# A change to a kernel

A Trainium2 kernel in Tile. Each change is traced through the code before it is run; then its result is given, and at the end why.

## The inputs

From the reference program:

~~~python
kernel_name = 'mk_sandwich_d1_jaxref_r8_07be8e'
~~~

The reference program's inputs, by name, type and shape:

~~~text
L0_attn_hidden_states: float32 [8, 512, 128]
L0_attn_Wq: float32 [256, 128]
L0_attn_Wk: float32 [256, 128]
L0_attn_Wv: float32 [1024, 128]
L0_attn_Wo: float32 [128, 1024]
L0_attn_g_weight: float32 [64]
L0_ffn_Wqkv: float32 [6, 128, 3072]
L0_ffn_q_scale: float32 [6, 64]
L0_ffn_k_scale: float32 [6, 64]
L0_ffn_Wo: float32 [6, 1024, 128]
L0_ffn_ln_g: float32 [6, 128]
L0_ffn_ln_b: float32 [6, 128]
L0_ffn_W1: float32 [6, 128, 682]
L0_ffn_b1: float32 [6, 682]
L0_ffn_W2: float32 [6, 341, 128]
L0_ffn_b2: float32 [6, 128]
~~~

## The kernel

This version passes the check below.

~~~python
from contextlib import ExitStack
import concourse.bass as bass
import concourse.tile as tile
from concourse import mybir
from concourse._compat import with_exitstack
from concourse.masks import make_identity
F32 = mybir.dt.float32
BF16 = mybir.dt.bfloat16
AF = mybir.ActivationFunctionType
ALU = mybir.AluOpType
AX = mybir.AxisListType
PSUM = bass.MemoryType.PSUM
P = 128
DM = 128
H = 16
FD = 16
HD = 64
W = 32
NEG = -(2.0**100)
EPS = 1e-5
FILL = 16
IN_STEP = 55
@with_exitstack
def sandwich_kernel(ctx: ExitStack, tc: tile.TileContext, ins: dict, out: bass.AP):
    nc = tc.nc
    x_d = ins["L0_attn_hidden_states"]
    B, N, _ = x_d.shape
    NB = N // P
    assert B >= 2
    DEPTH = ins["L0_ffn_Wqkv"].shape[0]
    INNER = H * HD
    DI = ins["L0_ffn_W2"].shape[1]
    CH = [(c, min(P, DI - c)) for c in range(0, DI, P)]
    NCH = len(CH)
    const = ctx.enter_context(tc.tile_pool(name="const", bufs=1))
    ident = const.tile([P, P], F32, tag="ident", name="ident")
    make_identity(nc, ident)
    identb = const.tile([P, P], BF16, tag="identb", name="identb")
    nc.vector.tensor_copy(identb, ident)
    eps = const.tile([P, 1], F32, tag="eps", name="eps")
    nc.vector.memset(eps, EPS)
    dram = ctx.enter_context(tc.tile_pool(name="dram", bufs=1, space=bass.MemoryType.DRAM))
    x1 = [dram.tile([P, NB, DM], F32, tag=f"x1_{b}", name=f"x1_{b}") for b in range(B)]
    state = [const.tile([P, N + 1], F32, tag=f"state_{b}", name=f"state_{b}") for b in range(B)]
    for b in range(B):
        nc.vector.memset(state[b][HD:P, 0:1], 0.0)
    NV = 3 * DEPTH + 2 * NCH * DEPTH
    vec = const.tile([P, NV + 1], F32, tag="vec", name="vec")
    g_c, b_c, b2_c = (vec[:, i * DEPTH : (i + 1) * DEPTH] for i in range(3))
    b1_c = vec[:, 3 * DEPTH : NV].rearrange("p (c l) -> p c l", l=DEPTH)
    gw = vec[:, NV : NV + 1]
    mask = const.tile([P, 2 * W], BF16, tag="mask", name="mask")
    mask0 = const.tile([P, 2 * W], BF16, tag="mask0", name="mask0")
    each = const.tile([2 * W, P], BF16, tag="each", name="each")
    for a in range(2):
        for w in range(4):
            nc.vector.tensor_copy(
                each[W * a : W * (a + 1), W * w : W * (w + 1)], ident[W * a : W * (a + 1), W * a : W * (a + 1)]
            )
    def transposed(ps, src, rows, cols):
        nc.tensor.transpose(ps[:cols, :rows], src, ident[:rows, :rows])
    tables, exps, divisions, copies = [], [], [], []
    def log_and_exp(behind):
        ld = nc.scalar.preload_act_table_set("natural_log_exp_and_others")
        if behind is not None:
            issue_behind(ld, behind)
        tables.append(ld)
    def gelu_only():
        ld = nc.scalar.preload_act_table_set("gelu_and_others")
        issue_behind(ld, exps[-1])
        tables.append(ld)
    def issue_behind(later, earlier):
        tc.add_manual_dep(
            later.ins, earlier.ins.name,
            mybir.DependencyInfo(mybir.DependencyClass.NoSync, mybir.DependencyReason.DATA),
            reason="order on an engine",
        )
    def inverse_root(dst, src, bias=0.0):
        ln = nc.scalar.activation(dst, src, AF.Ln, bias=bias)
        issue_behind(ln, tables[-1])
        exps.append(nc.scalar.activation(dst, dst, AF.Exp, scale=-0.5))
    def layer_norm(pool, dst, src, nb, by_log=False):
        st = pool.tile([P, nb, 6], F32, tag="ln_st", name="ln_st")
        mv = pool.tile([P, nb, 2], F32, tag="ln_mv", name="ln_mv")
        rs = pool.tile([P, nb], F32, tag="ln_rs", name="ln_rs")
        for j in range(nb):
            nc.vector.bn_stats(st[:, j, :], src[:, j, :])
        for j in range(nb):
            nc.vector.bn_aggr(mv[:, j, :], st[:, j, :])
        if by_log:
            inverse_root(rs, mv[:, :, 1], eps)
        else:
            nc.vector.tensor_scalar(rs, mv[:, :, 1], EPS, None, ALU.add)
            nc.scalar.activation(rs, rs, AF.Sqrt)
            nc.vector.reciprocal(rs, rs)
        for j in range(nb):
            nc.vector.tensor_scalar(
                dst[:, j, :], src[:, j, :], mv[:, j, 0:1], rs[:, j : j + 1], ALU.subtract, ALU.mult
            )
    psum = ctx.enter_context(tc.tile_pool(name="psum", bufs=2, space=PSUM))
    wl = ctx.enter_context(tc.tile_pool(name="wl", bufs=2))
    f2 = ctx.enter_context(tc.tile_pool(name="f2", bufs=2))
    f3 = ctx.enter_context(tc.tile_pool(name="f3", bufs=3))
    f1 = ctx.enter_context(tc.tile_pool(name="f1", bufs=1))
    HF = HD // 2
    NP = H // 2
    NQ = H // 4
    xin = {}
    def load_x(b):
        t = f2.tile([P, NP, W + P], F32, tag="kT", name=f"xin_{b}")
        xin[b] = t.rearrange("p a b -> p (a b)")[:, : NB * DM].rearrange("p (n d) -> p n d", d=DM)
        nc.sync.dma_start(xin[b], x_d[b].rearrange("(n p) d -> p n d", p=P))
    tw = wl.tile([P, 3, 2, 512], F32, tag="wqkv", name="tw")
    a_w = ins["attn_w"].rearrange("p (t s c) -> p t s c", t=3, s=2)
    nc.sync.dma_start(tw[:, 0], a_w[:, 0])
    load_x(0)
    nc.sync.dma_start(tw[:, 1], a_w[:, 1])
    nc.sync.dma_start(tw[:, 2], a_w[:, 2])
    nc.sync.dma_start(vec, ins["vectors"])
    wqk = tw[:, 0]
    wvT = tw[:, 1].rearrange("p s c -> p (s c)")
    woT = tw[:, 2].rearrange("p s (c d) -> p (s c) d", d=DM)
    keep = const.tile([P, P], F32, tag="keep", name="keep")
    nc.gpsimd.memset(keep, 1.0)
    nc.gpsimd.affine_select(
        out=keep, in_=keep, compare_op=ALU.is_ge, fill=0.0, base=0, pattern=[[1, P]], channel_multiplier=-1,
    )
    same = const.tile([P, P], F32, tag="same", name="same")
    nc.vector.memset(same, 0.0)
    for a in range(2):
        nc.vector.memset(same[HD * a : HD * (a + 1), HD * a : HD * (a + 1)], 1.0)
    eps4 = const.tile([P, 1], F32, tag="eps4", name="eps4")
    nc.vector.memset(eps4, 4.0 * EPS)
    t = f3.tile([P, 2, 512], F32, tag="v0", name="tri")
    tri = t.rearrange("p a b -> p (a b)")[:, : 2 * P].rearrange("p (a b) -> p a b", b=P)
    nc.gpsimd.memset(tri, 0.0)
    nc.gpsimd.affine_select(
        out=tri[:, 0, :], in_=tri[:, 0, :], compare_op=ALU.is_ge, fill=NEG,
        base=0, pattern=[[1, P]], channel_multiplier=-1,
    )
    nc.gpsimd.affine_select(
        out=tri[:, 1, :], in_=tri[:, 1, :], compare_op=ALU.is_ge, fill=NEG,
        base=0, pattern=[[-1, P]], channel_multiplier=1,
    )
    for qd in range(4):
        r = slice(qd * W, (qd + 1) * W)
        nc.vector.tensor_copy(mask[r].rearrange("p (s j) -> p s j", s=2), tri[r, :, r])
    nc.vector.tensor_copy(mask0, mask)
    nc.vector.memset(mask0[0:W, 0:W], NEG)
    NG = NQ * B
    bt = [dict() for _ in range(B)]
    gr = [dict() for _ in range(NG)]
    def norm_in(b):
        if b + 1 < B:
            load_x(b + 1)
        bt[b]["xl"] = xl = f1.tile([P, NB, DM], F32, tag="xn", name=f"xl_{b}")
        layer_norm(f2, xl, xin.pop(b), NB, by_log=True)
    def in_by_features(b):
        xl = bt[b].pop("xl")
        ps = psum.tile([P, NB, P], F32, tag="tr", name="tr")
        for j in range(NB):
            transposed(ps[:, j, :], xl[:, j, :], P, P)
        bt[b]["xlT"] = xlT = f2.tile([P, N], F32, tag="ge", name=f"xlT_{b}")
        nc.scalar.copy(xlT, ps.rearrange("p a b -> p (a b)"))
        cb = f2.tile([P, NB], F32, tag="cb", name=f"cb_{b}")
        nc.vector.memset(cb[:, 0:1], 0.0)
        nc.vector.tensor_reduce(cb[:, 1:NB], ps[:, : NB - 1, :], AX.X, ALU.add)
        for j in range(2, NB):
            nc.vector.tensor_tensor(cb[:, j : j + 1], cb[:, j : j + 1], cb[:, j - 1 : j], ALU.add)
        bt[b]["cb"] = cb
    def sums_before(b):
        ps = psum.tile([P, NP, NB], F32, tag="tr", name="vs")
        for c in range(NP):
            nc.tensor.matmul(ps[:, c, :], wvT[:, c * P : (c + 1) * P], bt[b]["cb"], start=True, stop=True)
        bt[b]["vs"] = vs = f2.tile([P, NP, NB], F32, tag="vs", name=f"vs_{b}")
        nc.vector.tensor_copy(vs, ps)
    def project_qk(G):
        b, g = divmod(G, NQ)
        gr[G]["qk"] = qk = f2.tile([P, 2, N], F32, tag="pe", name=f"tqk_{G}")
        for s in range(2):
            ps = psum.tile([P, N], F32, tag="tr", name="qk")
            nc.tensor.matmul(ps, wqk[:, s, g * P : (g + 1) * P], bt[b]["xlT"], start=True, stop=True)
            nc.scalar.copy(qk[:, s], ps)
    def project_v(G):
        b, g = divmod(G, NQ)
        gr[G]["v"] = v = f3.tile([P, NB, 4 * HD], F32, tag="v0", name=f"tv_{G}")
        for j0 in range(0, NB, 2):
            ps = psum.tile([P, 2, 4 * HD], F32, tag="tr", name="vv")
            for j in range(2):
                nc.tensor.matmul(
                    ps[:, j], bt[b]["xlT"][:, (j0 + j) * P : (j0 + j + 1) * P],
                    wvT[:, g * 4 * HD : (g + 1) * 4 * HD], start=True, stop=True,
                )
            nc.vector.tensor_copy(v[:, j0 : j0 + 2], ps)
    STEPS = [[0], [1], [2, 3]]
    steps = [(G, s) for G in range(NG) for s in range(len(STEPS))]
    def squares(k):
        G, s = steps[k]
        qk = gr[G]["qk"]
        sc = [psum.tile([P, 2, N], F32, tag="mm", name="sc") for _ in range(2)]
        at_, places = 0, []
        for m in STEPS[s]:
            n = N - m * P
            for h in range(4):
                r = slice(32 * h, 32 * h + 32)
                nc.tensor.matmul(
                    sc[h // 2][:, h % 2, at_ : at_ + n],
                    qk[r, 1, m * P : (m + 1) * P], qk[r, 0, m * P :], start=True, stop=True,
                    skip_group_check=True,
                )
            places.append((m, at_, n))
            at_ += n
        am = f2.tile([P, 4, 512], F32, tag=("qk", "v2")[k % 2], name="am")
        for i in range(2):
            nc.scalar.activation(
                am[:, 2 * i : 2 * i + 2, :at_], sc[i][:, :, :at_], AF.Square, bias=1.0, scale=0.25
            )
        for m, o, n in places:
            nc.vector.scalar_tensor_tensor(
                am[:, :, o : o + P], am[:, :, o : o + P], 1.0,
                keep.unsqueeze(1).to_broadcast([P, 4, P]), ALU.add, ALU.mult,
            )
        gr[G]["am", s] = am, places
    def weigh(k):
        G, s = steps[k]
        b, g = divmod(G, NQ)
        if s == 0:
            gr[G]["y"] = psum.tile([P, 2, N], F32, tag="s", name="y", bufs=1)
        y, v = gr[G]["y"], gr[G]["v"]
        am, places = gr[G].pop(("am", s))
        for m, o, n in places:
            for h in range(4):
                r = slice(HD * (h % 2), HD * (h % 2 + 1))
                nc.tensor.matmul(
                    y[r, h // 2, m * P :], v[:, m, h * HD : (h + 1) * HD], am[:, h, o : o + n],
                    start=(m == 0), stop=(m == NB - 1), skip_group_check=True,
                )
        if s == len(STEPS) - 1:
            yT = f2.tile([P, 2, NB, P], F32, tag="sq", name="yT")
            with tc.high_priority():
                for i in range(2):
                    nc.vector.tensor_tensor(
                        yT[:, i], y[:, i].rearrange("p (n m) -> p n m", m=P),
                        bt[b]["vs"][:, 2 * g + i, :].unsqueeze(2).to_broadcast([P, NB, P]), ALU.add,
                    )
            ysq = f2.tile([P, 2, N], F32, tag="t1", name="ysq")
            nc.scalar.activation(ysq, yT.rearrange("p a n m -> p a (n m)"), AF.Square)
            gr[G]["yT"], gr[G]["ysq"] = yT, ysq
    def head_norm(G):
        yT, ysq = gr[G].pop("yT"), gr[G].pop("ysq")
        rs = f2.tile([P, 2, N], F32, tag="t2", name="rs")
        for i in range(2):
            ps = psum.tile([P, N], F32, tag="tr", name="ms")
            nc.tensor.matmul(ps, same, ysq[:, i], start=True, stop=True)
            ln = nc.scalar.activation(rs[:, i], ps, AF.Ln, bias=eps4, scale=1.0 / HD)
            issue_behind(ln, tables[-1])
        exps.append(nc.scalar.activation(rs, rs, AF.Exp, scale=-0.5))
        gr[G]["yn"] = yn = f1.tile([P, 2, N], F32, tag=("qT", "pT", "on", "oT")[G % NQ], name="yn")
        nc.vector.scalar_tensor_tensor(
            yn.rearrange("p a n -> p (a n)"), yT.rearrange("p a n m -> p (a n m)"), gw,
            rs.rearrange("p a n -> p (a n)"), ALU.mult, ALU.mult,
        )
    def attn_out(b):
        po = psum.tile([P, NB, DM], F32, tag="tr", name="po")
        for nb in range(NB):
            for c in range(NP):
                nc.tensor.matmul(
                    po[:, nb, :], gr[NQ * b + c // 2]["yn"][:, c % 2, nb * P : (nb + 1) * P], woT[:, c, :],
                    start=(c == 0), stop=(c == NP - 1),
                )
        xr = f1.tile([P, NB, DM], F32, tag="xr", name="xr")
        nc.sync.dma_start(xr, x_d[b].rearrange("(n p) d -> p n d", p=P))
        t = f1.tile([P, NCH, N], F32, tag="gT", name="ao")
        ao = t[:, 0].rearrange("p (n d) -> p n d", d=DM)
        layer_norm(f2, ao, po, NB, by_log=True)
        nc.gpsimd.tensor_tensor(xr, xr, ao, ALU.add)
        nc.sync.dma_start(x1[b], xr)
        t = f1.tile([P, N], F32, tag="xnT", name="xs")
        bt[b]["xs"] = xs = t.rearrange("p (n d) -> p n d", d=DM)
        layer_norm(f2, xs, xr, NB, by_log=True)
    def to_state(b):
        xs = bt[b].pop("xs")
        ps = psum.tile([P, NB, P], F32, tag="tr", name="tr")
        for j in range(NB):
            transposed(ps[:, j, :], xs[:, j, :], P, P)
        pf = ps.rearrange("p a b -> p (a b)")
        for a in range(2):
            r = slice(HD * a, HD * (a + 1))
            nc.vector.tensor_copy(state[b][r, a : N + a], pf[r])
    def slot(k):
        G, ph = divmod(k, len(STEPS))
        b, g = divmod(G, NQ)
        if k < len(steps):
            squares(k)
        if ph == 0 and 0 <= G - 2 < NG:
            head_norm(G - 2)
        if ph == 1 and G + 1 < NG:
            project_qk(G + 1)
        if ph == 2 and G + 1 < NG:
            project_v(G + 1)
        if g == 0 and ph == 1 and b + 1 < B:
            norm_in(b + 1)
        if g == 1 and ph == 0 and b + 1 < B:
            in_by_features(b + 1)
        if g == 1 and ph == 1 and b + 1 < B:
            sums_before(b + 1)
        if g == 1 and ph == 2 and b >= 1 and k < len(steps):
            attn_out(b - 1)
        if g == 2 and ph == 2 and b >= 1 and k < len(steps):
            to_state(b - 1)
        if 0 <= k - 2 < len(steps):
            weigh(k - 2)
    rot = const.tile([P, 4, NB, HD], F32, tag="rot", name="rot")
    nc.sync.dma_start(rot, ins["rotary"].rearrange("k (n p) d -> p k n d", p=P))
    qks = const.tile([P, 2, DEPTH, HD], F32, tag="qks", name="qks")
    for s, nm in enumerate(("q_scale", "k_scale")):
        nc.sync.dma_start(
            qks[:, s].rearrange("p l d -> p (l d)"),
            ins[f"L0_ffn_{nm}"].rearrange("l d -> (l d)").partition_broadcast(P),
        )
    def load_layer(l):
        wqkv = wl.tile([P, 3, 2, 512], F32, tag="wqkv", name=f"wqkv_{l}")
        nc.sync.dma_start(
            wqkv, ins["L0_ffn_Wqkv"][l].rearrange("p (t s c) -> p t s c", t=3, s=2)
        )
        wo = wl.tile([P, NP, DM], F32, tag="wo", name=f"wo_{l}")
        nc.sync.dma_start(wo, ins["L0_ffn_Wo"][l].rearrange("(c p) d -> p c d", p=P))
        w1 = wl.tile([P, 2 * DI], F32, tag="w1", name=f"w1_{l}")
        nc.sync.dma_start(w1, ins["L0_ffn_W1"][l])
        w2 = wl.tile([P, NCH, DM], F32, tag="w2", name=f"w2_{l}")
        for c, (c0, cn) in enumerate(CH):
            nc.sync.dma_start(w2[:cn, c, :], ins["L0_ffn_W2"][l, c0 : c0 + cn, :])
        tab = wl.tile([P, 4, NB, HD], F32, tag="tab", name=f"tab_{l}")
        for s in range(2):
            sc = qks[:, s, l, :]
            nc.gpsimd.tensor_tensor(
                tab[:, 2 * s], rot[:, 2 * s], sc.unsqueeze(1).to_broadcast([P, NB, HD]), ALU.mult
            )
            for a, o in ((0, HF), (HF, 0)):
                nc.gpsimd.tensor_tensor(
                    tab[:, 2 * s + 1, :, a : a + HF],
                    rot[:, 2 * s + 1, :, a : a + HF],
                    sc[:, o : o + HF].unsqueeze(1).to_broadcast([P, NB, HF]),
                    ALU.mult,
                )
        return dict(wqkv=wqkv, wo=wo, w1=w1, w2=w2, tab=tab)
    def proj(u, s):
        L, b, j = u["L"], u["b"], u["j"]
        wqkv, tab = L["wqkv"], L["tab"]
        lhs = state[b][:, j * P : (j + 1) * P]
        if s == 0:
            u["ss"] = f2.tile([P, 2, H], F32, tag="ss", name="ss")
            u["qk"] = f2.tile([P, 2, H, 2, HF], F32, tag="qk", name="qk")
        ss, qk = u["ss"], u["qk"]
        ps = psum.tile([P, 2, H, HF], F32, tag="mm", name="mm")
        for a in range(2):
            nc.tensor.matmul(
                ps[:, a].rearrange("p h d -> p (h d)"), lhs, wqkv[:, s, a, :], start=True, stop=True
            )
        sq = f2.tile([P, H, 2, HF], F32, tag="sq", name="sq")
        t1 = f2.tile([P, 2, H, HF], F32, tag="t1", name="t1")
        t2 = f2.tile([P, 2, H, HF], F32, tag="t2", name="t2")
        def turned(a):
            nc.vector.tensor_tensor(
                t2[:, a], ps[:, 1 - a],
                tab[:, 2 * s + 1, j, HF * a : HF * (a + 1)].unsqueeze(1).to_broadcast([P, H, HF]),
                ALU.mult,
            )
        def straight():
            nc.vector.tensor_tensor(
                t1, ps,
                tab[:, 2 * s, j, :].rearrange("p (a d) -> p a d", a=2).unsqueeze(2)
                .to_broadcast([P, 2, H, HF]),
                ALU.mult,
            )
        def squared(a):
            nc.scalar.activation(sq[:, :, a, :], ps[:, a], AF.Square)
        turned(0)
        turned(1)
        straight()
        squared(0)
        squared(1)
        u["sq", s] = sq
        nc.gpsimd.tensor_tensor(qk[:, s].rearrange("p h a d -> p a h d"), t1, t2, ALU.add)
    def sum_squares(u, s):
        su = nc.vector.tensor_reduce(
            u["ss"][:, s], u["sq", s].rearrange("p h a d -> p h (a d)"), AX.X, ALU.add
        )
        if divisions:
            issue_behind(su, divisions[-1])
    def unit_length(u):
        ss, qk = u["ss"], u["qk"]
        inverse_root(ss, ss)
        nc.gpsimd.tensor_scalar(ss, ss, 1e12, None, ALU.min)
        for i in range(2):
            t = qk[:, i].rearrange("p h a d -> p h (a d)")
            nc.gpsimd.tensor_tensor(
                t, t, ss[:, i, :].unsqueeze(2).to_broadcast([P, H, HD]), ALU.mult
            )
    def values(u):
        L, b, j = u["L"], u["b"], u["j"]
        lhs = state[b][:, j * P : (j + 1) * P]
        v0 = f3.tile([P, 2, 512], F32, tag="v0", name="v0")
        ps = psum.tile([P, 2, 512], F32, tag="mm", name="mm")
        for p in range(2):
            nc.tensor.matmul(ps[:, p, :], lhs, L["wqkv"][:, 2, p, :], start=True, stop=True)
        u["v0"], u["v0ps"] = v0, ps
    def spread(u):
        j, v0 = u["j"], u["v0"]
        cp = nc.scalar.copy(v0, u.pop("v0ps"))
        if copies:
            issue_behind(cp, copies[-1])
        v2 = f2.tile([P, 4, 512], F32, tag="v2", name="v2")
        for p in range(2):
            if j == 0:
                nc.gpsimd.memset(v2[HD * p : HD * p + W, 0, :], 0.0)
            else:
                nc.sync.dma_start(v2[HD * p : HD * p + W, 0, :], u["B"]["v0"][P - W : P, p, :])
            nc.sync.dma_start(v2[HD * p + W : HD * (p + 1), 0, :], v0[0:W, p, :])
            for w in range(1, 4):
                nc.sync.dma_start(
                    v2[HD * p : HD * (p + 1), w, :], v0[W * (w - 1) : W * (w + 1), p, :]
                )
        u["B"]["v0"] = v0
        u["v2"] = v2
    def by_features(u, c):
        j, qk, B_ = u["j"], u["qk"], u["B"]
        if c == 0:
            u["qT"] = f1.tile([P, NP, P], F32, tag="qT", name="qT")
            if j == 0:
                B_["kT"] = f2.tile([P, NP, W + P], F32, tag="kT", name="kT")
                nc.gpsimd.memset(B_["kT"][:, :, :W], 0.0)
            u["kT"] = B_["kT"]
        for s in range(2):
            ps = psum.tile([P, 4, P], F32, tag="tr", name="tr")
            for i in range(4):
                h0 = 2 * (c + i)
                transposed(ps[:, i, :], qk[:, s, h0 : h0 + 2].rearrange("p h a d -> p (h a d)"), P, P)
            dst = u["qT"][:, c : c + 4, :] if s == 0 else u["kT"][:, c : c + 4, W:]
            with tc.high_priority():
                copies.append(nc.scalar.copy(dst, ps))
        if c == NP - 4 and j < NB - 1:
            B_["kT"] = f2.tile([P, NP, W + P], F32, tag="kT", name="kT")
            nc.gpsimd.tensor_copy(B_["kT"][:, :, :W], u["kT"][:, :, P:])
    def scores(u):
        qT, kT = u["qT"], u["kT"]
        sp = psum.tile([P, 2, NP, 2 * W], F32, tag="s", name="sp", bufs=1)
        for p in range(2):
            r = slice(W * p, W * (p + 1))
            lhs, mk = (identb, mask0) if u["j"] == 0 else (each[r], mask[r])
            nc.tensor.matmul(
                sp[:, p], lhs, mk.unsqueeze(1).to_broadcast([lhs.shape[0], NP, 2 * W]),
                start=True, stop=False, skip_group_check=True,
            )
        for pair in range(NP):
            for w in range(4):
                for p in range(2):
                    nc.tensor.matmul(
                        sp[W * w : W * (w + 1), p, pair, :],
                        qT[HD * p : HD * (p + 1), pair, W * w : W * (w + 1)],
                        kT[HD * p : HD * (p + 1), pair, W * w : W * (w + 2)],
                        start=False, stop=True, skip_group_check=True,
                    )
        mx = f2.tile([P, 2, NP], F32, tag="mx", name="mx")
        with tc.high_priority():
            nc.vector.tensor_reduce(mx, sp, AX.X, ALU.max, negate=True)
        pe = f2.tile([P, NP, 2, 2 * W], F32, tag="pe", name="pe")
        for pair in range(NP):
            for p in range(2):
                ex = nc.scalar.activation(
                    pe[:, pair, p, :], sp[:, p, pair, :], AF.Exp, bias=mx[:, p, pair : pair + 1]
                )
                issue_behind(ex, tables[-1])
        exps.append(ex)
        su = f2.tile([P, NP, 2], F32, tag="su", name="su")
        nc.vector.tensor_reduce(su, pe, AX.X, ALU.add)
        nc.vector.reciprocal(su, su)
        u["pe"], u["su"] = pe, su
    def by_keys(u):
        pe = u["pe"]
        u["pT"] = pT = f1.tile([P, NP, P], F32, tag="pT", name="pT")
        for c in range(0, NP, 4):
            ps = psum.tile([P, 4, P], F32, tag="tr", name="tr")
            for i in range(4):
                transposed(ps[:, i, :], pe[:, c + i].rearrange("p a k -> p (a k)"), P, P)
            with tc.high_priority():
                nc.scalar.copy(pT[:, c : c + 4, :], ps)
    def weigh_values(u):
        v2, pT, su = u["v2"], u["pT"], u["su"]
        po = psum.tile([P, 2, NP, HD], F32, tag="s", name="po", bufs=1)
        for pair in range(NP):
            for w in range(4):
                for p in range(2):
                    r = slice(HD * p, HD * (p + 1))
                    nc.tensor.matmul(
                        po[W * w : W * (w + 1), p, pair, :],
                        pT[r, pair, W * w : W * (w + 1)],
                        v2[r, w, HD * pair : HD * (pair + 1)],
                        start=True, stop=True,
                    )
        u["on"] = on = f1.tile([P, NP, 2, HD], F32, tag="on", name="on")
        with tc.high_priority():
            dv = nc.vector.tensor_tensor(
                on.rearrange("t c p d -> t p c d"), po,
                su.rearrange("t c p -> t p c").unsqueeze(3).to_broadcast([P, 2, NP, HD]), ALU.mult,
            )
        divisions.append(dv)
    def out_by_features(u):
        on = u["on"]
        u["oT"] = oT = f1.tile([P, NP, P], F32, tag="oT", name="oT")
        for c in range(0, NP, 4):
            ps = psum.tile([P, 4, P], F32, tag="tr", name="tr")
            for i in range(4):
                transposed(ps[:, i, :], on[:, c + i].rearrange("p a d -> p (a d)"), P, P)
            with tc.high_priority():
                nc.scalar.copy(oT[:, c : c + 4, :], ps)
    def out_project(u):
        L, b, j, oT = u["L"], u["b"], u["j"], u["oT"]
        py = psum.tile([P, P], F32, tag="tr", name="py")
        for c in range(NP):
            nc.tensor.matmul(py, L["wo"][:, c, :], oT[:, c, :], start=(c == 0), stop=(c == NP - 1))
        for a in range(2):
            r = slice(HD * a, HD * (a + 1))
            sl = state[b][r, j * P + a : (j + 1) * P + a]
            with tc.high_priority():
                nc.vector.tensor_tensor(sl, py[r], sl, ALU.add)
    def feed_norm(u):
        b = u["b"]
        ps = psum.tile([P, NB, P], F32, tag="mm", name="nx")
        for j in range(NB):
            transposed(ps[:, j, :], state[b][:, j * P : (j + 1) * P], P, P)
        u["xn"] = xn = f1.tile([P, NB, DM], F32, tag="xn", name="xn")
        layer_norm(f2, xn, ps, NB, by_log=True)
    def feed_hidden(u, c):
        L, l, xnT, gT = u["L"], u["l"], u["xnT"], u["gT"]
        w1 = L["w1"]
        c0, cn = CH[c]
        pg = psum.tile([P, 2, N], F32, tag="mm", name="mm")
        nc.tensor.matmul(pg[:cn, 0], w1[:, DI + c0 : DI + c0 + cn], xnT, start=True, stop=True)
        nc.tensor.addr_align(FILL)
        nc.tensor.matmul(pg[:cn, 1], w1[:, c0 : c0 + cn], xnT, start=True, stop=True)
        if c < NCH - 1:
            nc.tensor.addr_align(FILL)
        ge = f2.tile([P, N], F32, tag="ge", name="ge")
        gelu = nc.scalar.activation(ge[:cn], pg[:cn, 0], AF.Gelu, bias=b1_c[:cn, NCH + c, l : l + 1])
        with tc.high_priority():
            nc.vector.scalar_tensor_tensor(
                gT[:cn, c, :], pg[:cn, 1], b1_c[:cn, c, l : l + 1], ge[:cn], ALU.add, ALU.mult
            )
        issue_behind(gelu, tables[-1])
        if c == NCH - 1:
            log_and_exp(gelu)
    def feed_first(u):
        l, xn = u["l"], u["xn"]
        ps = psum.tile([P, NB, P], F32, tag="tr", name="tr")
        for j in range(NB):
            transposed(ps[:, j, :], xn[:, j, :], P, P)
        u["xnT"] = xnT = f1.tile([P, N], F32, tag="xnT", name="xnT")
        with tc.high_priority():
            nc.vector.tensor_scalar(
                xnT, ps.rearrange("p a b -> p (a b)"), g_c[:, l : l + 1], b_c[:, l : l + 1], ALU.mult, ALU.add
            )
    def feed_middle(u):
        u["gT"] = f1.tile([P, NCH, N], F32, tag="gT", name="gT")
        for c in range(NCH):
            feed_hidden(u, c)
    def feed_last(u):
        L, l, b, gT = u["L"], u["l"], u["b"], u["gT"]
        py = psum.tile([P, N], F32, tag="mm", name="py")
        for c, (c0, cn) in enumerate(CH):
            nc.tensor.matmul(
                py, L["w2"][:cn, c, :], gT[:cn, c, :], start=(c == 0), stop=(c == NCH - 1)
            )
        last = l == DEPTH - 1
        if last:
            fs = f1.tile([P, N], F32, tag="xnT", name="fs")
        for a in range(2):
            r = slice(HD * a, HD * (a + 1))
            sl = state[b][r, a : N + a]
            nc.vector.scalar_tensor_tensor(
                fs[r] if last else sl, py[r], b2_c[r, l : l + 1], sl, ALU.add, ALU.add
            )
        if last:
            ps = psum.tile([P, NB, P], F32, tag="tr", name="tr")
            for j in range(NB):
                transposed(ps[:, j, :], fs[:, j * P : (j + 1) * P], P, P)
            fo = f1.tile([P, NB, DM], F32, tag="xn", name="fo")
            layer_norm(f2, fo, ps, NB, by_log=True)
            xr = f1.tile([P, NB, DM], F32, tag="xr", name="xr")
            nc.sync.dma_start(xr, x1[b])
            nc.gpsimd.tensor_tensor(fo, fo, xr, ALU.add)
            nc.sync.dma_start(out[b].rearrange("(n p) d -> p n d", p=P), fo)
    log_and_exp(None)
    units = []
    for l in range(DEPTH):
        for b in range(B):
            whole = {}
            units += [dict(l=l, b=b, j=j, B=whole) for j in range(NB)]
    layers = {}
    def at(t, lag, step, *args, ends=False):
        if 0 <= t - lag < len(units) and (not ends or units[t - lag]["j"] == NB - 1):
            step(units[t - lag], *args)
    with tc.manual_schedule(engines={mybir.EngineType.PE}):
        norm_in(0)
        in_by_features(0)
        project_qk(0)
        project_v(0)
        sums_before(0)
        layers[0] = load_layer(0)
        for k in range(len(steps) + 2):
            slot(k)
        for t in range(len(units) + 7):
            if t < len(units):
                u = units[t]
                if u["l"] not in layers:
                    layers[u["l"]] = load_layer(u["l"])
                u["L"] = layers[u["l"]]
            gelus = 0 <= t - 5 < len(units) and units[t - 5]["j"] == NB - 1
            if gelus:
                gelu_only()
            at(t, 0, proj, 0)
            at(t, 3, out_project)
            at(t, 0, proj, 1)
            if t % NB == 1 and NB < t <= len(units) - NB * (B - 1):
                nc.tensor.addr_align(128, offset=IN_STEP)
            at(t, 2, by_keys)
            if t == 0:
                head_norm(NG - 1)
            at(t, 1, by_features, 0)
            at(t, 2, weigh_values)
            at(t, 0, values)
            if t == 1:
                attn_out(B - 1)
            if t == 3:
                to_state(B - 1)
            at(t, 0, sum_squares, 0)
            at(t, 0, sum_squares, 1)
            if not gelus:
                at(t, 0, unit_length)
            at(t, 1, by_features, 4)
            at(t, 0, spread)
            at(t, 3, feed_norm, ends=True)
            at(t, 4, feed_first, ends=True)
            at(t, 5, feed_middle, ends=True)
            if gelus:
                at(t, 0, unit_length)
            at(t, 6, feed_last, ends=True)
            at(t, 1, scores)
            at(t, 2, out_by_features)
def _rotary(n):
    import numpy as np
    f = np.float32
    half = np.arange(0, HD, 2, dtype=f)
    inv_freq = f(1.0) / f(10000.0) ** (half / f(HD))
    t = np.arange(n, dtype=f)
    ang = t[:, None] * inv_freq[None, :]
    base = (half + f(0.4 * HD)) / f(1.4 * HD)
    power = (t - f(n // 2)) / f(W // 2)
    scale = base[None, :] ** power[:, None]
    scale = np.concatenate([scale, scale], -1)
    cos = np.concatenate([np.cos(ang), np.cos(ang)], -1)
    sin = np.concatenate([-np.sin(ang), np.sin(ang)], -1)
    inv = f(1.0) / scale
    return np.stack([f(8.0) * cos * scale, f(8.0) * sin * scale, cos * inv, sin * inv]).astype(f)
def _vectors(given):
    import numpy as np
    cols = [given[f"L0_ffn_{nm}"].T for nm in ("ln_g", "ln_b", "b2")]
    b1 = given["L0_ffn_b1"]
    di = b1.shape[1] // 2
    for s in range(2):
        for c in range(0, di, P):
            n = min(P, di - c)
            part = np.zeros((P, b1.shape[0]), np.float32)
            part[:n] = b1[:, s * di + c : s * di + c + n].T
            cols.append(part)
    cols.append(np.tile(given["L0_attn_g_weight"], 2)[:, None])
    return np.ascontiguousarray(np.concatenate(cols, 1))
def _attn_weights(given):
    import numpy as np
    parts = []
    for nm in ("Wq", "Wk"):
        w = given[f"L0_attn_{nm}"].reshape(H, FD, DM)
        parts.append(np.pad(w, ((0, 0), (0, FD), (0, 0))).reshape(2 * FD * H, DM).T)
    parts.append(given["L0_attn_Wv"].T)
    parts.append(given["L0_attn_Wo"].T.reshape(H // 2, P, DM).transpose(1, 0, 2).reshape(P, H // 2 * DM))
    return np.ascontiguousarray(np.concatenate(parts, 1))
_INS = [
    "L0_attn_hidden_states", "L0_attn_Wq", "L0_attn_Wk", "L0_attn_Wv", "L0_attn_Wo", "L0_attn_g_weight",
    "L0_ffn_Wqkv", "L0_ffn_q_scale", "L0_ffn_k_scale", "L0_ffn_Wo", "L0_ffn_ln_g", "L0_ffn_ln_b",
    "L0_ffn_W1", "L0_ffn_b1", "L0_ffn_W2", "L0_ffn_b2",
]
def kernel(**inputs):
    import numpy as np
    import concourse.bacc as bacc
    from concourse.bass_utils import run_bass_kernel_spmd
    nc = bacc.Bacc("TRN2", target_bir_lowering=False, num_devices=1)
    given = {name: np.ascontiguousarray(inputs[name]) for name in _INS}
    w = given["L0_ffn_Wqkv"]
    d, m, _ = w.shape
    w = w.reshape(d, m, 3, H * HD)
    wq = w[:, :, :2].reshape(d, m, 2, H, 2, HD // 2).transpose(0, 1, 2, 4, 3, 5).reshape(d, m, 2, H * HD)
    wv = w[:, :, 2:].reshape(d, m, 1, H // 2, 2, HD).transpose(0, 1, 2, 4, 3, 5).reshape(d, m, 1, H * HD)
    given["L0_ffn_Wqkv"] = np.ascontiguousarray(np.concatenate([wq, wv], 2).reshape(d, m, 3 * H * HD))
    given["rotary"] = _rotary(given["L0_attn_hidden_states"].shape[1])
    given["vectors"] = _vectors(given)
    given["attn_w"] = _attn_weights(given)
    for nm in ("attn_Wq", "attn_Wk", "attn_Wv", "attn_Wo", "attn_g_weight",
               "ffn_ln_g", "ffn_ln_b", "ffn_b1", "ffn_b2"):
        del given[f"L0_{nm}"]
    arrays, aps = {}, {}
    for name, a in given.items():
        arrays[f"in_{name}_dram"] = a
        aps[name] = nc.dram_tensor(
            f"in_{name}_dram", a.shape, mybir.dt.from_np(a.dtype), kind="ExternalInput"
        ).ap()
    shape = given["L0_attn_hidden_states"].shape
    out = nc.dram_tensor("out_0_dram", shape, F32, kind="ExternalOutput").ap()
    with tile.TileContext(nc) as tc:
        sandwich_kernel(tc, aps, out)
    r = run_bass_kernel_spmd(nc, [arrays], core_ids=[0])
    return r.results[0]["out_0_dram"]
~~~

## The check

Each version is built for the chip and then run in the instruction-level simulator with its race detector on. The run must end, and the outputs must be finite and agree with the reference within bounds. A version can fail by a data race, a semaphore race, a deadlock, NaN or inf, wrong values, a read of memory that it has not written, or a refusal by the build. The simulator fills memory that was never written with NaN and refuses most reads of bytes that still belong to an earlier tile. Tile gives a tile its slot at its first write; tiles of one tag take their slots in the order in which the code first writes them, while other ready work may be reordered; a deadlock over slots is found when the kernel is built. The race detector takes semaphore waits and drains, with what follows from them, as order. Queue order serves between TensorE's matmuls and transposes, except in the row-tile case below; on another engine it does not order a compute instruction's write after an earlier compute instruction's read, whatever the distance. It also counts as data races, when nothing orders them, two engines on one PSUM bank and 32-partition quadrant, reads included; two matmuls from different row tiles of one tiling mode into one bank and quadrant; and two Pool instructions in which different Q7 cores both read or both write the same 16 partitions, the cores being counted from each operand's start partition. A wait on an engine's compute instruction covers its earlier compute instructions. Most reads of SBUF or PSUM bytes last written under another tensor's name are refused, padding included.

## Change 1, to the kernel above

~~~diff
--- before.py
+++ after.py
@@ -59,7 +59,7 @@
             )
     def transposed(ps, src, rows, cols):
         nc.tensor.transpose(ps[:cols, :rows], src, ident[:rows, :rows])
-    tables, exps, divisions, copies = [], [], [], []
+    tables, exps, divisions, copies, pcopies, maxima = [], [], [], [], [], []
     def log_and_exp(behind):
         ld = nc.scalar.preload_act_table_set("natural_log_exp_and_others")
         if behind is not None:
@@ -67,7 +67,7 @@
         tables.append(ld)
     def gelu_only():
         ld = nc.scalar.preload_act_table_set("gelu_and_others")
-        issue_behind(ld, exps[-1])
+        issue_behind(ld, pcopies[-1])
         tables.append(ld)
     def issue_behind(later, earlier):
         tc.add_manual_dep(
@@ -79,7 +79,7 @@
         ln = nc.scalar.activation(dst, src, AF.Ln, bias=bias)
         issue_behind(ln, tables[-1])
         exps.append(nc.scalar.activation(dst, dst, AF.Exp, scale=-0.5))
-    def layer_norm(pool, dst, src, nb, by_log=False):
+    def layer_norm(pool, dst, src, nb, by_log=False, later=False):
         st = pool.tile([P, nb, 6], F32, tag="ln_st", name="ln_st")
         mv = pool.tile([P, nb, 2], F32, tag="ln_mv", name="ln_mv")
         rs = pool.tile([P, nb], F32, tag="ln_rs", name="ln_rs")
@@ -93,10 +93,16 @@
             nc.vector.tensor_scalar(rs, mv[:, :, 1], EPS, None, ALU.add)
             nc.scalar.activation(rs, rs, AF.Sqrt)
             nc.vector.reciprocal(rs, rs)
-        for j in range(nb):
-            nc.vector.tensor_scalar(
-                dst[:, j, :], src[:, j, :], mv[:, j, 0:1], rs[:, j : j + 1], ALU.subtract, ALU.mult
-            )
+        def last(behind=None):
+            for j in range(nb):
+                t = nc.vector.tensor_scalar(
+                    dst[:, j, :], src[:, j, :], mv[:, j, 0:1], rs[:, j : j + 1], ALU.subtract, ALU.mult
+                )
+                if behind is not None:
+                    issue_behind(t, behind)
+        if later:
+            return last
+        last()
     psum = ctx.enter_context(tc.tile_pool(name="psum", bufs=2, space=PSUM))
     wl = ctx.enter_context(tc.tile_pool(name="wl", bufs=2))
     f2 = ctx.enter_context(tc.tile_pool(name="f2", bufs=2))
@@ -423,7 +429,7 @@
                 )
         u["B"]["v0"] = v0
         u["v2"] = v2
-    def by_features(u, c):
+    def by_features(u, c, which=(0, 1)):
         j, qk, B_ = u["j"], u["qk"], u["B"]
         if c == 0:
             u["qT"] = f1.tile([P, NP, P], F32, tag="qT", name="qT")
@@ -431,7 +437,7 @@
                 B_["kT"] = f2.tile([P, NP, W + P], F32, tag="kT", name="kT")
                 nc.gpsimd.memset(B_["kT"][:, :, :W], 0.0)
             u["kT"] = B_["kT"]
-        for s in range(2):
+        for s in which if isinstance(which, tuple) else (which,):
             ps = psum.tile([P, 4, P], F32, tag="tr", name="tr")
             for i in range(4):
                 h0 = 2 * (c + i)
@@ -439,7 +445,7 @@
             dst = u["qT"][:, c : c + 4, :] if s == 0 else u["kT"][:, c : c + 4, W:]
             with tc.high_priority():
                 copies.append(nc.scalar.copy(dst, ps))
-        if c == NP - 4 and j < NB - 1:
+        if c == NP - 4 and s == 1 and j < NB - 1:
             B_["kT"] = f2.tile([P, NP, W + P], F32, tag="kT", name="kT")
             nc.gpsimd.tensor_copy(B_["kT"][:, :, :W], u["kT"][:, :, P:])
     def scores(u):
@@ -463,7 +469,7 @@
                     )
         mx = f2.tile([P, 2, NP], F32, tag="mx", name="mx")
         with tc.high_priority():
-            nc.vector.tensor_reduce(mx, sp, AX.X, ALU.max, negate=True)
+            maxima.append(nc.vector.tensor_reduce(mx, sp, AX.X, ALU.max, negate=True))
         pe = f2.tile([P, NP, 2, 2 * W], F32, tag="pe", name="pe")
         for pair in range(NP):
             for p in range(2):
@@ -484,7 +490,7 @@
             for i in range(4):
                 transposed(ps[:, i, :], pe[:, c + i].rearrange("p a k -> p (a k)"), P, P)
             with tc.high_priority():
-                nc.scalar.copy(pT[:, c : c + 4, :], ps)
+                pcopies.append(nc.scalar.copy(pT[:, c : c + 4, :], ps))
     def weigh_values(u):
         v2, pT, su = u["v2"], u["pT"], u["su"]
         po = psum.tile([P, 2, NP, HD], F32, tag="s", name="po", bufs=1)
@@ -516,7 +522,7 @@
                 nc.scalar.copy(oT[:, c : c + 4, :], ps)
     def out_project(u):
         L, b, j, oT = u["L"], u["b"], u["j"], u["oT"]
-        py = psum.tile([P, P], F32, tag="tr", name="py")
+        py = psum.tile([P, P], F32, tag="s", name="py", bufs=1)
         for c in range(NP):
             nc.tensor.matmul(py, L["wo"][:, c, :], oT[:, c, :], start=(c == 0), stop=(c == NP - 1))
         for a in range(2):
@@ -530,7 +536,9 @@
         for j in range(NB):
             transposed(ps[:, j, :], state[b][:, j * P : (j + 1) * P], P, P)
         u["xn"] = xn = f1.tile([P, NB, DM], F32, tag="xn", name="xn")
-        layer_norm(f2, xn, ps, NB, by_log=True)
+        u["normed"] = layer_norm(f2, xn, ps, NB, by_log=True, later=True)
+    def feed_normed(u):
+        u.pop("normed")(maxima[-1])
     def feed_hidden(u, c):
         L, l, xnT, gT = u["L"], u["l"], u["xnT"], u["gT"]
         w1 = L["w1"]
@@ -616,18 +624,19 @@
                     layers[u["l"]] = load_layer(u["l"])
                 u["L"] = layers[u["l"]]
             gelus = 0 <= t - 5 < len(units) and units[t - 5]["j"] == NB - 1
-            if gelus:
-                gelu_only()
             at(t, 0, proj, 0)
-            at(t, 3, out_project)
             at(t, 0, proj, 1)
             if t % NB == 1 and NB < t <= len(units) - NB * (B - 1):
                 nc.tensor.addr_align(128, offset=IN_STEP)
             at(t, 2, by_keys)
+            if gelus:
+                gelu_only()
+            at(t, 3, out_project)
             if t == 0:
                 head_norm(NG - 1)
             at(t, 1, by_features, 0)
             at(t, 2, weigh_values)
+            at(t, 1, by_features, 4, 0)
             at(t, 0, values)
             if t == 1:
                 attn_out(B - 1)
@@ -637,7 +646,7 @@
             at(t, 0, sum_squares, 1)
             if not gelus:
                 at(t, 0, unit_length)
-            at(t, 1, by_features, 4)
+            at(t, 1, by_features, 4, 1)
             at(t, 0, spread)
             at(t, 3, feed_norm, ends=True)
             at(t, 4, feed_first, ends=True)
@@ -646,6 +655,7 @@
                 at(t, 0, unit_length)
             at(t, 6, feed_last, ends=True)
             at(t, 1, scores)
+            at(t, 3, feed_normed, ends=True)
             at(t, 2, out_by_features)
 def _rotary(n):
     import numpy as np
~~~

### Trace

Step 1. The hunks, in order.
- Two new lists, `pcopies` and `maxima`.
- `gelu_only` orders its table load behind `pcopies[-1]` instead of `exps[-1]`.
- `layer_norm` gains `later`, which returns the final DVE `tensor_scalar` loop as a closure, optionally ordered behind a given instruction.
- `by_features` gains `which`, choosing q (0) or k (1). It touches PSUM tag "tr" and SBUF tags "qT" and "kT". The kT carry now also requires `s == 1`.
- `scores` and `by_keys` record their max and copy.
- `py` in `out_project` moves from tag "tr" (2 slots) to "s" (1 slot).
- `feed_norm` defers its last part to `feed_normed`, holding an "mm" tile longer.
- Schedule: `proj 1` precedes `out_project`; `gelu_only` and `out_project` follow `by_keys`; `by_features, 4, 0` comes right after `weigh_values`; `by_features, 4, 1` keeps the old place; `feed_normed` follows `scores`.

Step 2. Names and Python. `for s in which if isinstance(which, tuple) else (which,)` parses as a conditional iterable. With c=0 it gives s=0,1; with c=4 it gives one value. NP=8, so `c == NP - 4` is c=4, and the carry happens once, in the s=1 call. `u["qT"]` and `u["kT"]` are set at c=0, before both c=4 calls. The first gelu tick is t=8 (unit 3, lag 5), and `pcopies` is filled from t=2. The first `feed_normed` is t=6, and `maxima` is filled from t=1. No list is empty when indexed.

Step 3. PSUM size. Taking N=512 (NB=4, as the one-bank `[P, N]` matmul outputs suggest), "s" holds 1024 fp32, two banks; "mm" is 2×2 banks; "tr" is 2×1. That is 8 banks, and `py` with 128 fp32 fits inside "s". No growth.

Step 4. Does `proj 1` before `out_project` change what is read? At tick t, `proj` reads block j of `state[b]` and `out_project` writes unit t-3. For j=3 that is block 0 of the same b, columns 0 to 128; the read is of columns 384 to 511. For j=0..2, unit t-3 belongs to another b, since B >= 2. The bytes are disjoint, so the values stand.

Step 5. Can `py` in "s" lock? First writes go y, then per tick py(t-3), po(t-2), sp(t-1). py needs sp of unit t-2 released: its max and exps are done once `by_keys` of that unit has transposed `pe`, and those transposes now precede `out_project` on PE. po needs the two DVE adds that read py; those need only py and state. sp needs po's division. Each wait looks backwards, so this chain has no cycle.

Step 6. The deferred norm. `nx` is the "mm" tile after `values` at t=6,10,...; the next "mm" users are `proj` of the next tick, after `scores` on PE. `mv` and `rs` have two slots, and no other `layer_norm` falls between `feed_norm` and `feed_normed` in that tick, because feed_last falls at t mod 4 = 1. The DVE instructions behind `maxima[-1]` wait for sp, which does not need xn. That closes without a cycle.

Step 7. The gelu load. The pT copy of unit t-2 reads transposes of that unit's `pe`, hence follows its exps by data. At t=len+4, `pcopies[-1]` dates from tick len+1, so `feed_norm`'s Ln and Exp of tick len+2 are no longer explicitly ahead of the load. The Trainium skill's ScalarE page says the compiler's pass puts a load before each activation that needs one, so on that account it costs time; how this explicit preload is treated is not printed.

Step 8. The moved `by_features, 4, 0`. What are the "tr" slots and "qT" doing at its first trip, t=1?
Attention leaves `yn` tiles in f1 with `tag=("qT", "pT", "on", "oT")[G % NQ]`, bufs=1. The group G = NQ*(B-1) holds the single "qT" slot. Its reader is the matmul in `attn_out(B-1)`: `gr[NQ * b + c // 2]["yn"]`, called under `if t == 1`.
At t=1, unit 0 enters `by_features`. Its `u["qT"]` is a new tile under tag "qT", and gets a slot only when that `yn` is released, that is, after the matmuls of `attn_out(B-1)`.

Step 9. "tr" tiles at t=1 by hand, in code order. `by_keys` and `out_by_features` are out of range (unit -1).
- `by_features, 0`, s=0: four transposes into slot A. The ACT copy goes to `qT[:, 0:4]` and must wait for `attn_out`. Slot A stays held.
- s=1: transposes into slot B. The copy goes to `kT`, another pool and tag, which does not depend on `attn_out`. Slot B is freed.
- `weigh_values`: unit -1, nothing.
- `by_features, 4, 0` (new place): transposes into slot B. The copy goes to `qT[:, 4:8]` of the same unallocated tile. Slot B stays held.
- `values`: tag "mm", does not free "tr".
- `attn_out(7)` for B=8: `po = psum.tile([P, NB, DM], F32, tag="tr", name="po")` needs a "tr" slot for its first matmul. Both are held.

Step 10. Can either slot become free? A and B are released only after the copies into qT. Those copies need the "qT" slot. That needs the last read of `yn`. That read is the matmul into `po`, which needs A or B. The circle is complete: po → tr → qT copy → "qT" slot → attn_out → po.

Step 11. Did the old order escape this? Before, both c=4 calls came after `attn_out`, so at `po` only slot A was blocked; slot B returned after the kT copy, `po` took it, `yn` was released and the q copy followed. The change consumes precisely that one spare slot. Moving `py` out of "tr" gives no help at t=1, since unit -2 does not exist.

Step 12. Could reordering save it? PE is under `manual_schedule(engines={mybir.EngineType.PE})`, so the transposes stay ahead of `attn_out`. Besides, tiles of one tag take their first write in code order, so `po` cannot overtake the third "tr" tile. `tc.high_priority()` on the copies gives them no memory. `yn` and qT cannot coexist, since f1 has bufs=1. No schedule avoids it.

Step 13. Weighing. The state, `py`, deferred-norm and `which` changes hold up; the late gelu load is at most an unclear point. The slot cycle at t=1 is certain and is met while slots are allotted, before any simulation. The forecast is that the build reports a deadlock over the "tr" slots against "qT".

Verdict before the run: it deadlocks (chance of passing: 3 in 100).

### Result

The version deadlocked.

~~~text
DeadlockException: Deadlock detected!
Tile tab_2_21636 (needed by I-21637, InstTensorTensor from kernel.py::342) is waiting for a slot of tag 'tab' of pool 'wl' (bufs=2); all of that tag's slots are held by tab_0_227, tab_1_12507.
Tile wqkv_1_12497 (needed by I-12498, InstDMACopy from kernel.py::329) is waiting for a slot of tag 'wqkv' of pool 'wl' (bufs=2); all of that tag's slots are held by tw_120, wqkv_0_217.
Tile wo_2_21628 (needed by I-21629, InstDMACopy from kernel.py::333) is waiting for a slot of tag 'wo' of pool 'wl' (bufs=2); all of that tag's slots are held by wo_0_219, wo_1_12499.
Tile w1_2_21630 (needed by I-21631, InstDMACopy from kernel.py::335) is waiting for a slot of tag 'w1' of pool 'wl' (bufs=2); all of that tag's slots are held by w1_0_221, w1_1_12501.
Tile w2_2_21632 (needed by I-21633, InstDMACopy from kernel.py::338) is waiting for a slot of tag 'w2' of pool 'wl' (bufs=2); all of that tag's slots are held by w2_0_223, w2_1_12503.
Tile xr_51799 (needed by I-51800, InstDMACopy from kernel.py::598) is waiting for a slot of tag 'xr' (without tag= or offset=, a tile's tag is its name) of pool 'f1' (bufs=1); all of that tag's slots are held by xr_3866.
Tile qT_3808 (needed by I-3816, InstTensorCopy from kernel.py::447) is waiting for a slot of tag 'qT' (without tag= or offset=, a tile's tag is its name) of pool 'f1' (bufs=1); all of that tag's slots are held by yn_3557.
Tile po_3833 (needed by I-3834, InstMatmult from kernel.py::273) is waiting for a slot of tag 'tr' of pool 'psum' (bufs=2); all of that tag's slots are held by tr_3811, tr_3823.
If the tiles on a line above must be live at the same time, raise bufs= for their tag or give some of them another tag.
  line 728, in kernel: with tile.TileContext(nc) as tc:
~~~

## Trying a fix

Steps 8 to 10 found it. `qT_3808` waits for `yn_3557`; `po_3833` finds "tr" held by `tr_3811` and `tr_3823`, the latter being the q tile of the moved `by_features, 4, 0`. At t=1, `attn_out(B - 1)` must precede that call; moving it keeps the change's placement on every tick.

~~~diff
--- before.py
+++ after.py
@@ -637,8 +637,8 @@
             at(t, 1, by_features, 0)
             at(t, 2, weigh_values)
+            if t == 1:
+                attn_out(B - 1)
             at(t, 1, by_features, 4, 0)
             at(t, 0, values)
-            if t == 1:
-                attn_out(B - 1)
             if t == 3:
                 to_state(B - 1)
~~~

At `po`, only the first q tile holds a "tr" slot; the k copy frees the other. The `attn_out` matmuls then release `yn`, the q copies proceed and the next q tile gets its slot. `attn_out` needs nothing from `values`, so crossing it adds no cycle and no space. The `tab`, `wqkv` and `xr` lines should vanish as consequences. The remaining risks are the one-slot "s" chain and the gelu load's weaker ordering at the tail. Chance of passing: 84 in 100.

The patched version passed the check.

The pass confirms that the loop was the only fault the check objects to. The patched version was not run on a chip. The patch cures the fault for the check and keeps every hunk; it gives up only the old place of `attn_out(B - 1)` behind `values` at t=1. The try's "must precede that call" holds for these tags and slot counts: giving `yn` or `qT` a tag of its own would break the loop too, if SBUF has room.

## Why change 1 failed

The deciding rule is Tile's: tiles of one tag get their first write in code order, and a slot comes back only after the last use of its tile. With two "tr" slots, and with `yn` and `qT` sharing one slot, two q halves may not both sit in "tr" while the matmuls into `po` have yet to read `yn`. Before the change, `at(t, 1, by_features, 4)` stood after `attn_out`, which left one "tr" slot for `po`.

On a chip. The build stops while the instructions are being ordered, so no program exists and nothing reaches a chip.

The trace in hindsight. Steps 8 to 10 decided it, and the message and the passing run bear them out.

One slip, in step 11: "both c=4 calls came after `attn_out`". The kernel before the change has a single c=4 call, which handles q and k; the spare-slot argument survives.

Step 7's doubt about the late gelu load lay on how a preload is treated, which is not printed. The patched version keeps that ordering and passes, so the check does not object to it. N=512 in step 3 was inferred from the one-bank `[P, N]` matmul outputs; `STEPS`, which ends at block 3, agrees.

To carry over. When a call that fills a rotating PSUM tag is moved ahead of another user of that tag, count the slots whose evacuating copy waits for an SBUF slot, and check whether that SBUF slot's last reader needs the same PSUM tag, itself or through what it waits for.
